# A change to a kernel

A Trainium2 kernel in raw Bass. Each change is traced through the code before it is run; then its result is given, and at the end why.

## The kernel

This version passes the check below. Parts that the changes do not touch are left out, as marked.

~~~python
from contextlib import ExitStack
from math import log, pi
import numpy as np
import concourse.bass as bass
from concourse import mybir
LAYERS = (0, 1, 2, 3, 4, 5, 6, 7)
F32 = mybir.dt.float32
BF16 = mybir.dt.bfloat16
F16 = mybir.dt.float16
I32 = mybir.dt.int32
ALU = mybir.AluOpType
ACT = mybir.ActivationFunctionType
AXX = mybir.AxisListType.X
P = 128
B, S, D = 4, 1024, 128
NT = B * S // P
GROUP = 4
GT = GROUP * P
# ... lines 19 to 23 left out
        self.eng, self.sem, self.n = eng, sem, 0
    def do(self, ins):
        ins.then_inc(self.sem, 1)
        self.n += 1
    def sync(self):
        self.eng.wait_ge(self.sem, self.n)
    def step(self, ins):
        self.do(ins)
        self.sync()
    def restart(self):
        if self.n:
            self.sync()
            self.eng.sem_clear(self.sem)
        self.n = 0
class Core:
    def __init__(self, nc, ctx, dram):
        self.nc, self.ctx, self.dram = nc, ctx, dram
# ... lines 41 to 44 left out
        self.XT = self.sb("XT", [P, B * S])
        self.ident = self.sb("ident", [P, P])
        self.ident16 = self.sb("ident16", [P, P], BF16)
        self.mhalf = self.sb("mhalf", [P, P])
        self.ones_row = self.sb("ones_row", [1, P])
        self.psum = ctx.enter_context(nc.psum_tensor("psum", [P, 8, 512], F32))
# ... lines 51 to 56 left out
    def sb(self, name, shape, dt=F32, ctx=None):
        return (ctx or self.ctx).enter_context(self.nc.sbuf_tensor(name, shape, dt))
    def sem(self, name):
        if self.layer_sems is None:
            return self.ctx.enter_context(self.nc.semaphore(name))
        self.layer_sems.append(self.sem_ctx.enter_context(self.nc.semaphore(name)))
        return self.layer_sems[-1]
# ... lines 64 to 76 left out
def layer_norm(k, tag, twice=False, affine=None, affine_in=None, place=None):
# ... lines 78 to 86 left out
    ctx = k.layer_ctx
# ... lines 88 to 96 left out
    halves = [slice(h * NT // 2, (h + 1) * NT // 2) for h in range(2)]
# ... lines 98 to 100 left out
        for at in halves:
# ... lines 102 to 143 left out
    def scalar(a):
# ... lines 145 to 155 left out
        for g in range(NG):
# ... lines 157 to 160 left out
            dst = k.XT[:, g * GT:(g + 1) * GT]
# ... lines 162 to 173 left out
    k.add(vector=vector, tensor=tensor, scalar=scalar, gpsimd=gpsimd)
# ... lines 175 to 182 left out
    last = count // 2 - 1
# ... lines 184 to 186 left out
def sine_ffn(k):
    nc, d, ctx = k.nc, k.dram, k.layer_ctx
# ... lines 189 to 193 left out
    b2 = k.sb("sf_b2", [1, GT], ctx=ctx)
# ... lines 195 to 200 left out
    w_in, own, pre, presin, coef_in = (k.sem(f"sf_{n}") for n in ("w_in", "own", "pre", "presin", "coef_in"))
# ... lines 202 to 217 left out
        body(0, 0, 0, first=True)
# ... lines 219 to 257 left out
        def body(n, i, g, first=False):
# ... lines 259 to 280 left out
    def scalar(a):
# ... lines 282 to 288 left out
        def take_sine(n, g, f):
            a.wait_ge(frac[f], n + 1)
            a.wait_ge(gated[f], n + 1)
            nc.scalar.activation(sn[f][:, :], r[f][:, :], ACT.Sin, scale=6.283185).then_inc(sine[f], 1)
# ... lines 293 to 295 left out
        def body(n, i, g, first=False):
# ... lines 297 to 327 left out
    k.add(sync=sync, vector=vector, scalar=scalar, tensor=tensor)
def delta_net(k):
    nc, d, ctx = k.nc, k.dram, k.layer_ctx
    H = d["L0_attn_Wb"].shape[1]
    HD = D // H
    C = P // B
    HC = C // 2
    NCH = S // C
    Q = 4
# ... lines 337 to 352 stand in the diff
        at = arena[:, place[0]:place[0] + size]
# ... lines 354 to 399 stand in the diff
    var_in, root_in, norm_in, aff_in, om_in, back_in, x_in = map(sem, ("var_in", "root_in", "norm_in", "aff_in", "om_in", "back_in", "x_in"))
    layer = k.layers
    XTc = k.XT[:, :].rearrange("p (c b t) -> p c b t", c=NCH, b=B)
    xt = layer_norm(k, "dn", place=lambda i, g: XTc[:, g * (NCH // 2):(g + 1) * (NCH // 2), bass.ds(i, 1), :].rearrange("p c o t -> p c (o t)"))
    bank = lambda n: k.psum[:, n, :]
    WS, XB = 4, 7
    def sync(s):
        if layer:
# ... lines 408 to 428 stand in the diff
            s.dma_start(macro(Tt[m % 2]), of_macro(tst, m)).then_inc(t_loaded[m % 2], 16)
# ... lines 430 to 436 stand in the diff
            for b in range(B):
                dst = om[b, m * P:(m + 1) * P, :].rearrange("(q t) e -> t q e", q=Q)
                s.dma_start(dst, O[m % 2][b * C:(b + 1) * C, :, :]).then_inc(om_in, 16)
            s.wait_ge(om_in, B * 16 * (m + 1))
            if m >= 2:
                s.wait_ge(x_in, m - 1)
            s.dma_start(back[m % 2], om[:, m * P:(m + 1) * P, :].rearrange("b p e -> p b e")).then_inc(back_in, 16)
# ... lines 444 to 477 stand in the diff
            if y == 0:
                t.wait_ge(t_loaded[m % 2], 16 * (m // 2 + 1))
                if c:
                    t.wait_ge(wt_out, c)
# ... lines 482 to 488 stand in the diff
        def turn_w(c):
            t.wait_ge(xa_out, c + 1)
            nc.tensor.transpose(k.psum[:, XB, 2 * D:3 * D], X[c % 3][:, 0, :], k.ident[:, :]).then_inc(wt_in, 1)
# ... lines 492 to 499 left out
        def to_state(c, y):
            m, q = c // Q, c % Q
            t.wait_ge(v_in, 2 * c + y + 1)
            if q == 0 and y == 0:
                t.wait_ge(km_in, 2 * (m + 1))
# ... lines 505 to 517 left out
        def present(c, y):
# ... lines 519 to 522 left out
                    t.wait_ge(p_loaded[m % 2], 16 * (m // 2 + 1))
            for h in range(y * HP, (y + 1) * HP):
# ... lines 525 to 531 stand in the diff
        t.wait_ge(w_in, 64)
        for g in range(2):
            t.wait_ge(xt[g], NG // 2 + 1)
        for m in range(M + 2):
# ... lines 536 to 547 stand in the diff
            turn_w(c) if c == 0 else None
        for c in range(NCH):
# ... lines 550 to 559 left out
            if c < NCH - 2:
                solved_part(c + 2, 0)
            to_state(c, 1)
            if c < NCH - 2:
                solved_part(c + 2, 1)
        for y in range(2):
# ... lines 566 to 614 stand in the diff
                a.wait_ge(v_in, 2 * (c - 2))
            nc.scalar.copy(X[c % 3].rearrange("p y (h e) -> p h y e", h=H),
                           k.psum[:, XB, 0:2 * D].rearrange("p (h y e) -> p h y e", h=H, y=2)).then_inc(xa_out, 1)
        def turned(c):
# ... lines 619 to 621 left out
            nc.scalar.copy(Wt[c % 2], k.psum[:, XB, 2 * D:3 * D]).then_inc(wt_out, 1)
        def outputs(m):
# ... lines 624 to 626 left out
            nc.scalar.copy(O[m % 2].rearrange("p q e -> p (q e)"), bank(5 + m % 2)).then_inc(o_out, 1)
        solution(0)
# ... lines 629 to 634 stand in the diff
                outputs(c // Q - 1)
            if c < NCH - 2:
                solution(c + 2)
# ... lines 638 to 694 stand in the diff
        def affine(m):
            o = O[m % 2]
            p.wait_ge(norm_in, m + 1)
            c_.step(nc.gpsimd.tensor_tensor(o, o, lnw[:, :].unsqueeze(1).to_broadcast([P, Q, D]), ALU.mult))
            c_.step(nc.gpsimd.tensor_tensor(o, o, lnb[:, :].unsqueeze(1).to_broadcast([P, Q, D]), ALU.add))
            c_.restart()
            p.sem_inc(aff_in, 1)
        def add(m):
            p.wait_ge(back_in, 16 * (m + 1))
            xs = k.X[:, :, :].rearrange("p (b m) e -> p b m e", b=B)[:, :, m, :]
            nc.gpsimd.tensor_tensor(xs, xs, back[m % 2], ALU.add).then_inc(x_in, 1)
        half_keys(0)
        half_keys(1)
        for m in range(M):
            roots(m)
            affine(m)
            if m < M - 2:
# ... lines 712 to 714 left out
        add(M - 1)
        p.wait_ge(x_in, M)
# ... lines 717 to 759 stand in the diff
                v.wait_ge(xa_out, c + 1)
            nc.vector.tensor_tensor(V[y], X[c % 3][:, 1, :], k.psum[:, WS, 0:D], ALU.subtract).then_inc(v_in, 1)
# ... lines 762 to 767 left out
        def join(c, y):
            if y == 0:
# ... lines 770 to 772 left out
                nc.vector.tensor_scalar(Vs[c % 2], V[0], upper_half[:, 0:1], None, ALU.mult).then_inc(low_v, 1)
# ... lines 774 to 776 left out
            nc.vector.scalar_tensor_tensor(Vs[c % 2], V[1], upper_half[:, 1:2], Vs[c % 2], ALU.mult, ALU.add).then_inc(vs_in, 1)
# ... lines 778 to 790 left out
        def normalise(m):
            z = m % 2
            v.wait_ge(root_in, m + 1)
            for q in range(Q):
                c_.do(nc.vector.tensor_scalar(O[z][:, q, :], O[z][:, q, :], mv[z][:, q, 0:1], root[z][:, q:q + 1], ALU.subtract, ALU.mult))
# ... lines 796 to 813 stand in the diff
                if c >= Q and c % Q == 2 and y == 0:
                    normalise(c // Q - 1)
        measure(M - 1)
        normalise(M - 1)
    k.add(sync=sync, vector=vector, scalar=scalar, tensor=tensor, gpsimd=gpsimd)
def channel_mix(k):
    nc, d, ctx = k.nc, k.dram, k.layer_ctx
# ... lines 821 to 823 left out
    part = [k.sb(f"cm_part{q}", [P, GT], ctx=ctx) for q in range(2)]
# ... lines 825 to 829 left out
    w_in, own, a_own = (k.sem(f"cm_{n}") for n in ("w_in", "own", "a_own"))
    mix_in = [k.sem(f"cm_mix_in{g}") for g in range(2)]
    rk = [k.free_sem(f"cm_rk{g}") for g in range(2)]
    acted = [k.free_sem(f"cm_acted{g}") for g in range(2)]
# ... lines 834 to 837 left out
    def sync(s):
        if layer:
            s.wait_ge(k.layer_done, layer)
        for dst, src in ((wr, "cm_wr"), (wk, "cm_wk"), (wv, "cm_wv"), (mu, "cm_mu")):
            s.dma_start(dst[:, :], d[src]).then_inc(w_in, 16)
# ... lines 843 to 909 left out
    k.add(sync=sync, vector=vector, scalar=scalar, tensor=tensor)
def dense_experts(k):
    nc, d, ctx = k.nc, k.dram, k.layer_ctx
# ... lines 913 to 919 left out
    lg, pr, w = (k.sb(f"de_{n}", [P, NT, E], ctx=ctx) for n in ("lg", "pr", "w"))
# ... lines 921 to 923 left out
    w_in, own, centred, exped, weighed, a_own = (k.sem(f"de_{n}") for n in ("w_in", "own", "centred", "exped", "weighed", "a_own"))
# ... lines 925 to 940 left out
        for dst, src in ((gw, "L1_ffn_gate_w"), (gb, "de_gb"), (ew, "de_ew"), (eb, "L1_ffn_expert_b")):
# ... lines 942 to 1012 left out
    def vector(v):
# ... lines 1014 to 1021 left out
        wide = lambda x: x[:, :].unsqueeze(2).to_broadcast([P, NT, E])
# ... lines 1023 to 1063 left out
    k.add(sync=sync, vector=vector, scalar=scalar, tensor=tensor, gpsimd=gpsimd)
def test_time_mlp(k):
    nc, d, ctx = k.nc, k.dram, k.layer_ctx
# ... lines 1067 to 1069 left out
    T = P // B
    NCH = S // T
    SWEEPS = 3
    R = 3 * P
# ... lines 1074 to 1092 left out
    b1, b2 = ws[:, D:D + 1], ws[:, D + 1:D + 2]
    bank = lambda n: k.psum[:, n, :]
    PREP, HB, PB, YB, QB, DB, TB, WB = range(8)
    w_in = k.sem("tt_w_in")
# ... lines 1097 to 1102 left out
        for dst, src in ((wkv, "L1_attn_W_KV"), (wq, "L1_attn_W_Q"), (w0, "tt_w0"), (earlier, "tt_earlier"), (ones, "tt_ones")):
# ... lines 1104 to 1322 left out
    q_psum, hq, sq, a_q, yq = ([k.sem(f"tt_{n}{g}") for g in range(2)] for n in ("q_psum", "hq", "sq", "a_q", "yq"))
# ... lines 1324 to 1386 left out
    k.add(sync=sync, vector=vector, scalar=scalar, tensor=tensor, gpsimd=gpsimd)
# ... lines 1388 to 1390 left out
    def of(self, per, add=0, by=1):
# ... lines 1392 to 1396 left out
def attention(k, tag, H, HD, blocked):
    nc, d, ctx = k.nc, k.dram, k.layer_ctx
# ... lines 1399 to 1401 left out
    NTB = S // P
# ... lines 1403 to 1420 left out
    parts = {n: [k.sb(f"{tag}_p{n}{g}", [P, 3, GT], BF16, ctx=ctx) for g in range(2)] for n in "qk"}
# ... lines 1422 to 1439 left out
    stk = {n: nc.dram_tensor(f"{tag}_{n}stk", (N, KR, S), BF16, kind="Internal").ap() for n in "qk"}
    bank = lambda n: k.psum[:, n, :]
# ... lines 1442 to 1444 left out
    w_in, ready, own, p_own, v_done = map(mk, ("w_in", "ready", "own", "p_own", "v_done"))
# ... lines 1446 to 1456 left out
    if blocked:
        xt = layer_norm(k, tag)
        n_w = 4
        O = k.XT
# ... lines 1461 to 1466 left out
    def heads(eng, body):
        for c in range(first_heads):
            body(Head(0, c), c)
        with eng.Fori(0, rounds) as i:
            for c in range(first_heads, first_heads + 3):
                body(Head(i, c), None)
        for c in range(N - last_heads, N):
            body(Head(0, c), c)
    def ring(n, at):
        which = 0 if n.c == 0 and at < 10 else -1
        slot = (17 * n.c + at + which) % 3
        back = 17 * n.c + at + which - 3
# ... lines 1479 to 1486 left out
    def sync(s):
# ... lines 1488 to 1500 left out
        with s.Fori(0, B) as i:
            for g in range(2):
                s.wait_ge(split[g], i + 1)
                k.plain(s)
                for n in "qk":
                    for blk, part in enumerate(order[n]):
                        dst = stk[n][bass.ds(i * H, H), blk * HD:(blk + 1) * HD, g * GT:(g + 1) * GT]
# ... lines 1508 to 1511 left out
        def load(n):
            b = n.c % 3
            for t_, dst in (("q", qs), ("k", ks)):
                src = stk[t_][bass.ds(n.of(1), 1), :, :].rearrange("n r s -> (n r) s")
# ... lines 1516 to 1536 left out
    def tensor(t):
# ... lines 1538 to 1567 left out
        def key_scores(n, x_, h):
            b = n.c % 3
            slot, wait = ring(n, 2 * x_ + h + (x_ >= 5))
            if wait:
                t.wait_ge(*wait)
                k.plain(t)
            nc.tensor.matmul(bank(4 + slot), ks[b][K0:P, x_ * P:(x_ + 1) * P], qs[b][K0:P, h * HALF:(h + 1) * HALF],
                             start=True, stop=True).then_inc(st_in[h], 1)
# ... lines 1576 to 1598 left out
        def body(n, c):
            for x_ in range(NTB):
                if x_ == 0:
                    t.wait_ge(m_in[n.c % 3], n.third(48, 49))
                lead = n.at((x_ + LEAD) // NTB)
                r = (x_ + LEAD) % NTB
                ahead = c is None or lead.c < N
# ... lines 1606 to 1614 stand in the diff
                    values(n, (x_ - 3) // 2)
                if x_ == 4 and c != 0:
                    turn_out(n.at(-1), (n, 10))
        for R in range(LEAD):
            n = Head(0, R // NTB)
            if R % NTB == 0:
# ... lines 1621 to 1626 left out
    def scalar(a):
        with a.Fori(0, B) as i:
            for g in range(2):
# ... lines 1630 to 1632 left out
                for z, n in enumerate("qk"):
                    if blocked:
                        nc.scalar.copy(parts[n][g][:, 0, :], bank(3 * g + z)).then_inc(upper_in[g], 1)
                    else:
                        nc.scalar.activation(parts[n][g][:, 0, :], bank(3 * g + z), ACT.Identity, bias=bias[:, z:z + 1]).then_inc(upper_in[g], 1)
                a.wait_ge(rest_in[g], i + 2)
                k.plain(a)
                for n in "qk":
                    nc.scalar.copy(parts[n][g][:, 1, :], rest[n][g][:, :]).then_inc(middle_in[g], 1)
        def take_out(n):
# ... lines 1643 to 1646 left out
            nc.scalar.copy(oT[n.c % 3][:, :], bank(VB)).then_inc(oT_in, 1)
        def body(n, c):
            for x_ in range(NTB):
                for h in range(2):
                    slot, _ = ring(n, 2 * x_ + h + (x_ >= 5))
                    a.wait_ge(st_in[h], n.of(8, x_ + 1))
                    if c != 0 and x_ % 2 == 0 and h == 0:
                        a.wait_ge(pv, n.of(4, x_ // 2 - 3))
                    nc.scalar.activation(pt[2 * x_ + h][:, :], bank(4 + slot), ACT.Exp, scale=SCALE).then_inc(pt_in, 1)
# ... lines 1656 to 1670 left out
        c_ = Chain(p, p_own)
# ... lines 1672 to 1731 left out
    def vector(v):
        c_ = Chain(v, own)
# ... lines 1734 to 1740 left out
        with v.Fori(0, B) as i:
            for g in range(2):
                v.wait_ge(projected[g], i + 1)
                k.plain(v)
                src = bank(3 * g + 2).rearrange("p (m h e) -> p h m e", m=GROUP, h=H)
                dst = vall[:, bass.ds(i * H, H), g * GROUP:(g + 1) * GROUP, 0:HD]
# ... lines 1747 to 1763 left out
        def row_max(n, r):
# ... lines 1765 to 1772 left out
            src = k.psum[:, 2 * slot:2 * slot + 2, :].rearrange("p b s -> p (b s)")
# ... lines 1774 to 1788 left out
        def finish(n, at):
            g = n.c % 3
            slot, _ = ring(*at)
            osum = bank(4 + slot)[:, 0:NTB * V1].rearrange("p (r e) -> p r e", e=V1)
            v.wait_ge(turned, n.of(1, 2))
            if blocked:
# ... lines 1795 to 1798 left out
                dst = O[:, :].rearrange("p (r c) -> p r c", r=NTB)[:, :, bass.ds(n.of(HD), HD)]
            else:
# ... lines 1801 to 1804 left out
                dst = onorm[g][:, :, :]
# ... lines 1806 to 1819 left out
        for R in range(LEAD):
# ... lines 1821 to 1827 left out
    k.add(sync=sync, vector=vector, scalar=scalar, tensor=tensor, gpsimd=gpsimd)
    if blocked:
        project_out(k, tag, O, H, HD, all_done, 1)
def project_out(k, tag, O, H, HD, head_done, N):
    nc, d, ctx = k.nc, k.dram, k.layer_ctx
    NTB = S // P
# ... lines 1834 to 1836 left out
    w_in = k.sem(f"{tag}_ow_in")
# ... lines 1838 to 1887 left out
    k.add(sync=sync, vector=vector, scalar=scalar, tensor=tensor)
def routed_ffn(k):
    nc, d, ctx = k.nc, k.dram, k.layer_ctx
    E, _, HID = d["L3_ffn_w1"].shape
    G, KEEP, K = 4, 2, 2
    PAIR = NT * K
# ... lines 1894 to 1898 left out
    consts = k.sb("rf_consts", [P, G * G + E * E + PAIR + E * K * E + 2 + P], ctx=ctx)
# ... lines 1900 to 1904 left out
    tri4, tri8, pos, delta, half, ones = const(G * G), const(E * E), const(PAIR), const(E * K * E), const(2), const(P)
# ... lines 1906 to 1910 left out
    lg, pr, sc = (k.sb(f"rf_{n}", [P, NT, E], ctx=ctx) for n in ("lg", "pr", "sc"))
# ... lines 1912 to 1939 left out
    w_in, own, p_own, centred, exped, counted, counts, xg_in, table_ps, table_in, routed, zeroed, folded, hs_in, ht_ps, ht_in, last_ps = map(
        one, ("w_in", "own", "p_own", "centred", "exped", "counted", "counts", "xg_in", "table_ps", "table_in", "routed",
              "zeroed", "folded", "hs_in", "ht_ps", "ht_in", "last_ps"))
    staged, hid, sig, u_in, outp = pair("staged"), pair("hid"), pair("sig"), pair("u_in", True), pair("outp", True)
# ... lines 1944 to 1948 left out
    bank = lambda n: k.psum[:, n, :]
# ... lines 1950 to 1952 left out
        for dst, src in ((sw1, "rf_sw1"), (sw2, "rf_sw2"), (sw3, "rf_sw3"), (gw, "rf_gw"), (eb, "rf_eb"), (consts, "rf_consts")):
# ... lines 1954 to 2062 left out
    def vector(v):
# ... lines 2064 to 2086 left out
        wide = lambda x: x.unsqueeze(2).to_broadcast([P, NT, E])
# ... lines 2088 to 2101 left out
        flat = lambda x: x[:, :, :, :].rearrange("p n a b -> p n (a b)")
# ... lines 2103 to 2158 left out
    k.add(sync=sync, vector=vector, scalar=scalar, tensor=tensor, gpsimd=gpsimd)
BUILDERS = {7: routed_ffn, 4: lambda k: attention(k, "sa", 8, 16, False), 6: lambda k: attention(k, "ba", 16, 8, True),
            2: test_time_mlp, 3: dense_experts, 5: channel_mix, 0: delta_net, 1: sine_ffn}
def build(nc, dram, out):
    with ExitStack() as ctx:
        k = Core(nc, ctx, dram)
        stored = k.sem("stored")
        def halves(g):
            g.wait_ge(k.consts_in, 64)
            nc.gpsimd.tensor_copy(k.ident16[:, :], k.ident[:, :]).then_inc(k.ident16_in, 1)
        k.add(gpsimd=halves)
# ... lines 2170 to 2174 left out
        k.add(sync=load)
# ... lines 2176 to 2190 left out
        for n, which in enumerate(LAYERS):
# ... lines 2192 to 2211 left out
        k.add(sync=store)
        block = ctx.enter_context(nc.Block())
        @block.sync
        def _(s):
# ... lines 2216 to 2218 left out
        def _(t):
# ... lines 2220 to 2222 left out
        def _(a):
# ... lines 2224 to 2226 left out
        def _(v):
# ... lines 2228 to 2230 left out
        def _(g):
            for f in k.programs["gpsimd"]:
                f(g)
def lay_out(inputs):
# ... lines 2235 to 2239 left out
    col = lambda n: a[n].reshape(-1, P).T
    a["sf_cols"] = np.ascontiguousarray(np.stack([col("L0_ffn_b1"), col("L0_ffn_quantum_phases"),
                                                  col("L0_ffn_quantum_weights_real"), col("L0_ffn_quantum_weights_imag")], 1))
    a["sf_b2"] = np.tile(a["L0_ffn_b2"], GROUP)[None]
    a["dn_wqkv"] = np.concatenate([a[f"L0_attn_W{n}"] for n in "qkvb"], 1)
    a["dn_lnw"] = np.tile(a["L0_attn_ln_w"], (P, 1))
    a["dn_lnb"] = np.tile(a["L0_attn_ln_b"], (P, 1))
# ... lines 2247 to 2253 stand in the diff
    a["cm_mu"] = np.ascontiguousarray(np.stack([a["L2_ffn_mu_r"], a["L2_ffn_mu_k"]], 1))
    a["de_gb"] = np.tile(a["L1_ffn_gate_b"], GROUP)[None]
# ... lines 2256 to 2258 left out
    step = np.arange(P) % (P // B)
# ... lines 2260 to 2268 left out
    for tag, heads in (("sa", 8), ("ba", 16)):
        wide = D // heads + 1
# ... lines 2271 to 2274 left out
    E, G, K = 8, 4, 2
# ... lines 2276 to 2281 left out
    before = lambda n: np.tile((np.arange(n)[None, :] < np.arange(n)[:, None]).astype(f).reshape(-1), (P, 1))
# ... lines 2283 to 2285 left out
    half = np.stack([np.arange(P) < P // 2, np.arange(P) >= P // 2], 1)
# ... lines 2287 to 2300 left out
~~~

## The check

Each version is built for the chip and then run in the instruction-level simulator with its race detector on. The run must end, and the outputs must be finite and agree with the reference within bounds. A version can fail by a data race, a semaphore race, a deadlock, NaN or inf, wrong values, a read of memory that it has not written, or a refusal by the build. The simulator fills memory that was never written with NaN and refuses most reads of bytes that still belong to an earlier tile.

## Change 1, to the kernel above

~~~diff
--- before.py
+++ after.py
@@ -337,16 +337,20 @@
     M = NCH // Q
     HP = H // 2
     W = H * C
-    BLK = 2 * H
+    NB = M // 2
+    NC8 = NCH // NB
     wqkv = k.sb("dn_wqkv", [P, 3 * D + H], ctx=ctx)
     lnw = k.sb("dn_lnw", [P, D], ctx=ctx)
     lnb = k.sb("dn_lnb", [P, D], ctx=ctx)
-    consts = k.sb("dn_consts", [P, 2 * C + D + 4], ctx=ctx)
-    causal, own_heads = consts[:, 0:2 * C], consts[:, 2 * C:2 * C + D]
-    parity, upper_half = consts[:, 2 * C + D:2 * C + D + 2], consts[:, 2 * C + D + 2:2 * C + D + 4]
+    consts = k.sb("dn_consts", [P, C + D + 6], ctx=ctx)
+    causal, own_heads = consts[:, 0:C], consts[:, C:C + D]
+    parity, upper_half, upper_lane = (consts[:, C + D + 2 * j:C + D + 2 * j + 2] for j in range(3))
     R = k.sb("dn_R", [P, NCH, 2, D], ctx=ctx)
     QK = k.sb("dn_QK", [P, NCH, B, 2, C], ctx=ctx)
-    arena = k.sb("dn_arena", [P, C * W + 2 * BLK * HC * HC + BLK * (HC - 1) * (HC - 1)], ctx=ctx)
+    unit = k.XT[:, :].rearrange("p (c e) -> p c e", c=NCH)
+    SPACE = 2 * (2 * 2 * D + Q * D + 2 * Q * P + Q * W + Q * W // 2) + HC * HP * C + HP * (HC - 1) ** 2 + 2 * HP * HC * HC + \
+        2 * (2 * Q * W + 2 * Q * D + D + B * D + 2 * D) + 3 * 2 * D
+    arena = k.sb("dn_arena", [P, SPACE], ctx=ctx)
     place = [0]
     def take(*shape):
         size = int(np.prod(shape))
@@ -354,46 +358,45 @@
         place[0] += size
         names = "abcde"[:len(shape)]
         return at.rearrange(f"p ({' '.join(names)}) -> p {' '.join(names)}", **{n: s for n, s in zip(names, shape)}) if len(shape) > 1 else at
-    lanes = take(C, H, C)
-    L, Tl = take(BLK, HC, HC), take(BLK, HC, HC)
-    prod = take(BLK * (HC - 1) * (HC - 1))
-    place[0] = C * W
     sq, sig = [take(2, D) for _ in range(2)], [take(2, D) for _ in range(2)]
-    vs = take(2, D)
-    kpar = [take(Q, P) for _ in range(2)]
-    Pst, KKst = [take(Q, H, C) for _ in range(2)], [take(Q, H, C) for _ in range(2)]
-    place[0] = C * W
+    kraw = [take(Q, D) for _ in range(2)]
+    kpar = [take(Q, B, 2, C) for _ in range(2)]
+    place[0] = 0
+    back, O = [take(B, D) for _ in range(2)], [take(Q, D) for _ in range(2)]
+    place[0] = 2 * (2 * 2 * D + Q * D + 2 * Q * P)
+    Pst, KKst = [take(Q * B // 2, HP, C) for _ in range(2)], [take(Q * B // 2, HP, HC) for _ in range(2)]
+    L, Tl = take(HC, HP, HC), take(HC, HP, HC)
+    T32 = take(HC, HP, C)
+    prod = take(HP * (HC - 1) ** 2)
     Tt, Pm = [take(Q, H, C) for _ in range(2)], [take(Q, H, C) for _ in range(2)]
     Km = [[take(Q, D) for _ in range(2)] for _ in range(2)]
     X = [take(2, D) for _ in range(3)]
     Wt = [take(P) for _ in range(2)]
     state = [take(B, D) for _ in range(2)]
     V, Vs = [take(D) for _ in range(2)], [take(D) for _ in range(2)]
-    O, back = [take(Q, D) for _ in range(2)], [take(B, D) for _ in range(2)]
-    beta = [k.sb(f"dn_beta{z}", [P, 2 * H], ctx=ctx) for z in range(2)]
-    ss = [k.sb(f"dn_ss{z}", [P, 2 * H], ctx=ctx) for z in range(2)]
-    kscale = k.sb("dn_kscale", [P, 2 * H], ctx=ctx)
-    vscale = k.sb("dn_vscale", [P, 2 * H], ctx=ctx)
-    half = k.sb("dn_half", [P, 2 * H], ctx=ctx)
+    assert place[0] <= SPACE, (place[0], SPACE)
+    beta = [k.sb(f"dn_beta{z}", [P, Q, H], ctx=ctx) for z in range(2)]
+    ss = [k.sb(f"dn_ss{z}", [P, Q, H], ctx=ctx) for z in range(2)]
     stats = k.sb("dn_stats2", [P, Q, 6], ctx=ctx)
     mv = [k.sb(f"dn_mv2{z}", [P, Q, 2], ctx=ctx) for z in range(2)]
     var = k.sb("dn_var", [P, Q], ctx=ctx)
     root = [k.sb(f"dn_root2{z}", [P, Q], ctx=ctx) for z in range(2)]
     om = nc.dram_tensor("dn_om", (B, S, D), F32, kind="Internal").ap()
-    kst = nc.dram_tensor("dn_kst", (NCH, P, W), F32, kind="Internal").ap()
-    pst = nc.dram_tensor("dn_pst", (NCH, P, W), F32, kind="Internal").ap()
-    tst = nc.dram_tensor("dn_tst", (NCH, P, W), F32, kind="Internal").ap()
-    by_lane = lambda x: x.rearrange("c (b j) e -> (c b) (j e)", b=B)
-    of_macro = lambda x, m: x[m * Q:(m + 1) * Q, :, :].rearrange("q p e -> p q e")
+    kst = nc.dram_tensor("dn_kst", (NB, 2, NC8, B, C, HP * HC), F32, kind="Internal").ap()
+    pst = nc.dram_tensor("dn_pst", (NCH, B, C, 2, HP * C), F32, kind="Internal").ap()
+    tst = nc.dram_tensor("dn_tst", (NCH, B, C, 2, HP * C), F32, kind="Internal").ap()
+    of_macro = lambda x, m: x[m * Q:(m + 1) * Q].rearrange("q b t z e -> (b t) q (z e)")
     macro = lambda x: x.rearrange("p q h t -> p q (h t)")
+    head = lambda h: h % 2 * HP + h // 2
     sem = lambda n: k.sem(f"dn_{n}")
     w_in, own, p_own = map(sem, ("w_in", "own", "p_own"))
-    tok_in, tok_free, acted, ss_in, scale_in, r_in = map(sem, ("tok_in", "tok_free", "acted", "ss_in", "scale_in", "r_in"))
-    qt_in, qt_out, kt_in, kt_out = map(sem, ("qt_in", "qt_out", "kt_in", "kt_out"))
-    kpar_in, gram_in, kk_in, p_in = map(sem, ("kpar_in", "gram_in", "kk_in", "p_in"))
+    tok_in, vs_done, acted, ss_in, pow_in = map(sem, ("tok_in", "vs_done", "acted", "ss_in", "pow_in"))
+    unit_in, bk_in, bv_in = map(sem, ("unit_in", "bk_in", "bv_in"))
+    qt_in, qt_out, kt_in, kt_out, kb_turned, kb_out = map(sem, ("qt_in", "qt_out", "kt_in", "kt_out", "kb_turned", "kb_out"))
+    gram_in, kk_low, kk_in, p_in = map(sem, ("gram_in", "kk_low", "kk_in", "p_in"))
     k_stored, p_stored, lanes_in = map(sem, ("k_stored", "p_stored", "lanes_in"))
-    l_in, clear_in, t_in, tx_in = map(sem, ("l_in", "clear_in", "t_in", "tx_in"))
-    t_stored = [sem(f"t_stored{m}") for m in range(M)]
+    clear_in, t_in, tx_in = map(sem, ("clear_in", "t_in", "tx_in"))
+    t_stored = [sem(f"t_stored{g}") for g in range(NB)]
     t_loaded, p_loaded = [sem(f"t_loaded{z}") for z in range(2)], [sem(f"p_loaded{z}") for z in range(2)]
     km_in, xa_in, xa_out, wt_in, wt_out, qs_done, pv_done = map(sem, ("km_in", "xa_in", "xa_out", "wt_in", "wt_out", "qs_done", "pv_done"))
     ws_in, v_in, s_in, state_in, low_v, vs_in, o_out = map(sem, ("ws_in", "v_in", "s_in", "state_in", "low_v", "vs_in", "o_out"))
@@ -408,21 +411,32 @@
             s.wait_ge(k.layer_done, layer)
         for dst, src in ((wqkv, "dn_wqkv"), (lnw, "dn_lnw"), (lnb, "dn_lnb"), (consts, "dn_consts")):
             s.dma_start(dst[:, :], d[src]).then_inc(w_in, 16)
+        def store_t(g):
+            s.wait_ge(tx_in, 2 * (g + 1))
+            for z in range(2):
+                dst = tst[g * NC8:(g + 1) * NC8, :, :, z, :].rearrange("c b (y t) e -> (c b y) t e", y=2)
+                s.dma_start(dst, T32[z * (P // 2):(z + 1) * (P // 2), :, :, :].rearrange("p t h s -> p t (h s)")).then_inc(t_stored[g], 16)
         for m in range(M):
-            s.wait_ge(kk_in, 2 * (m + 1))
-            s.dma_start(of_macro(kst, m), macro(KKst[m % 2])).then_inc(k_stored, 16)
-            s.wait_ge(p_in, 4 * (m + 1))
-            s.dma_start(of_macro(pst, m), macro(Pst[m % 2])).then_inc(p_stored, 16)
-            s.wait_ge(k_stored, 16 * (m + 1))
-            some = slice(m * Q * B, (m + 1) * Q * B)
-            s.dma_start(lanes[some, :, :, :].rearrange("p j h t -> p (j h t)"), by_lane(kst)[some, :]).then_inc(lanes_in, 16)
-            s.wait_ge(p_stored, 16 * (m + 1))
-        s.wait_ge(tx_in, 2)
-        for m in range(M):
-            some = slice(m * Q * B, (m + 1) * Q * B)
-            s.dma_start(by_lane(tst)[some, :], lanes[some, :, :, :].rearrange("p j h t -> p (j h t)")).then_inc(t_stored[m], 16)
+            g, at = m // 2, slice(m % 2 * Q, (m % 2 + 1) * Q)
+            rows = [(b2, z, slice(b2 * P // 2 + z * C, b2 * P // 2 + (z + 1) * C)) for b2 in range(2) for z in range(2)]
+            s.wait_ge(kk_in, 4 * (m + 1))
+            for b2, z, part in rows:
+                dst = kst[g, z, at, b2::2, :, :].rearrange("q a t e -> t q a e")
+                s.dma_start(dst, KKst[m % 2][part, :, :, :].rearrange("p (q a) h t -> p q a (h t)", q=Q)).then_inc(k_stored, 16)
+            s.wait_ge(p_in, 2 * (m + 1))
+            for b2, z, part in rows:
+                dst = pst[m * Q:(m + 1) * Q, b2::2, :, z, :].rearrange("q a t e -> t q a e")
+                s.dma_start(dst, Pst[m % 2][part, :, :, :].rearrange("p (q a) h t -> p q a (h t)", q=Q)).then_inc(p_stored, 16)
+            if m % 2:
+                s.wait_ge(k_stored, 64 * (m + 1))
+                if g:
+                    s.wait_ge(t_in, g)
+                s.dma_start(L.rearrange("p t h s -> p (t h s)"), kst[g].rearrange("z c b (y t) e -> (z c b y) (t e)", y=2)).then_inc(lanes_in, 16)
+            elif m >= 4:
+                store_t(m // 2 - 2)
+        s.wait_ge(p_stored, 64 * M)
         def load(m):
-            s.wait_ge(t_stored[m], 16)
+            s.wait_ge(t_stored[m // 2], 32)
             if m >= 2:
                 s.wait_ge(xa_out, Q * (m - 1))
                 s.wait_ge(pv_done, Q * (m - 1))
@@ -430,7 +444,10 @@
             s.dma_start(macro(Pm[m % 2]), of_macro(pst, m)).then_inc(p_loaded[m % 2], 16)
         load(0)
         load(1)
+        store_t(NB - 2)
         for m in range(M):
+            if m == M - 4:
+                store_t(NB - 1)
             if m < M - 2:
                 load(m + 2)
             s.wait_ge(aff_in, m + 1)
@@ -444,34 +461,47 @@
     def tensor(t):
         def token_products(u):
             if u:
-                t.wait_ge(tok_free, u)
+                t.wait_ge(vs_done, u)
+                t.wait_ge(acted, 4 * u)
             for q in range(2):
                 last = nc.tensor.matmul(k.psum[:, q, 0:2 * D + H], k.XT[:, (2 * u + q) * P:(2 * u + q + 1) * P], wqkv[:, D:3 * D + H],
                                         start=True, stop=True)
             last.then_inc(tok_in, 1)
         def queries(m):
-            if m:
+            if m >= 2:
+                t.wait_ge(kb_out, m - 1)
+            elif m:
                 t.wait_ge(qt_out, m)
             nc.tensor.matmul(bank(2), wqkv[:, 0:D], k.XT[:, m * GT:(m + 1) * GT], start=True, stop=True).then_inc(qt_in, 1)
         def turn_keys(m):
-            t.wait_ge(r_in, 4 * (m + 1))
+            t.wait_ge(unit_in, m + 1)
             if m:
-                t.wait_ge(kt_out, m)
+                t.wait_ge(kt_out, 2 * m)
             for q in range(Q):
-                last = nc.tensor.transpose(k.psum[:, 3, q * P:(q + 1) * P], R[:, Q * m + q, 0, :], k.ident[:, :])
+                last = nc.tensor.transpose(k.psum[:, 3, q * P:(q + 1) * P], unit[:, Q * m + q, :], k.ident[:, :])
             last.then_inc(kt_in, 1)
+            t.wait_ge(bk_in, m + 1)
+            t.wait_ge(qt_out, min(m + 2, M))
+            if m == M - 1:
+                t.wait_ge(kb_out, m)
+            for q in range(Q):
+                last = nc.tensor.transpose(k.psum[:, 2, q * P:(q + 1) * P], R[:, Q * m + q, 0, :], k.ident[:, :])
+            last.then_inc(kb_turned, 1)
         def gram(m):
-            t.wait_ge(kpar_in, 2 * (m + 1))
+            t.wait_ge(kt_out, 2 * (m + 1))
+            t.wait_ge(kb_out, m + 1)
+            t.wait_ge(qt_out, m + 1)
             if m:
-                t.wait_ge(p_in, 4 * m)
+                t.wait_ge(p_in, 2 * m)
+                t.wait_ge(kk_in, 4 * m)
             for q in range(Q):
-                for z in range(2):
+                for b in range(B):
                     for hp in range(HP):
                         rows = slice(hp * C, (hp + 1) * C)
-                        for b in range(B):
-                            out = k.psum[b * C:(b + 1) * C, 4 + hp, :].rearrange("p (y x) -> p y x", y=2)
-                            last = nc.tensor.matmul(out[:, :, (2 * q + z) * C:(2 * q + z + 1) * C], kpar[z][rows, q, b * C:(b + 1) * C],
-                                                    QK[rows, Q * m + q, b, :, :], start=True, stop=True)
+                        col = (q * B // 2 + b // 2) * 2 * C
+                        last = nc.tensor.matmul(k.psum[b % 2 * (P // 2):(b % 2 + 1) * (P // 2), 4 + hp, col:col + 2 * C],
+                                                kpar[m % 2][rows, q, b, :, :].rearrange("p z t -> p (z t)"),
+                                                QK[rows, Q * m + q, b, :, :].rearrange("p y t -> p (y t)"), start=True, stop=True)
             last.then_inc(gram_in, 1)
         def solved_part(c, y):
             m, q = c // Q, c % Q
@@ -482,7 +512,7 @@
             for h in range(y * HP, (y + 1) * HP):
                 for b in range(B):
                     at = slice(b * C, (b + 1) * C)
-                    last = nc.tensor.matmul(k.psum[at, XB, 2 * h * HD:2 * (h + 1) * HD], Tt[m % 2][at, q, h, :],
+                    last = nc.tensor.matmul(k.psum[at, XB, 2 * h * HD:2 * (h + 1) * HD], Tt[m % 2][at, q, head(h), :],
                                             R[at, c, :, h * HD:(h + 1) * HD], start=True, stop=True)
             if y:
                 last.then_inc(xa_in, 1)
@@ -525,7 +555,7 @@
                 for b in range(B):
                     at = slice(b * C, (b + 1) * C)
                     col = q * D + h * HD
-                    last = nc.tensor.matmul(k.psum[at, 5 + m % 2, col:col + HD], Pm[m % 2][at, q, h, :], Vs[c % 2][at, h * HD:(h + 1) * HD],
+                    last = nc.tensor.matmul(k.psum[at, 5 + m % 2, col:col + HD], Pm[m % 2][at, q, head(h), :], Vs[c % 2][at, h * HD:(h + 1) * HD],
                                             start=False, stop=True, skip_group_check=True)
             if y:
                 last.then_inc(pv_done, 1)
@@ -536,12 +566,15 @@
             if m < M:
                 token_products(2 * m)
                 queries(m)
+            if m >= 2:
+                gram(m - 2)
+            if m < M:
                 token_products(2 * m + 1)
             if 1 <= m <= M:
                 turn_keys(m - 1)
-            if m >= 2:
-                gram(m - 2)
-        t.wait_ge(p_in, 4 * M)
+        t.wait_ge(p_in, 2 * M)
+        t.wait_ge(kk_in, 4 * M)
+        t.wait_ge(bv_in, M)
         for c in range(2):
             for y in range(2):
                 solved_part(c, y)
@@ -566,49 +599,59 @@
             present(NCH - 1, y)
     def scalar(a):
         def act(u):
-            z = u % 2
+            z, m, two = u % 2, u // 2, slice(u % 2 * 2, u % 2 * 2 + 2)
             a.wait_ge(tok_in, u + 1)
             if u >= 2:
-                a.wait_ge(r_in, 2 * (u - 1))
+                a.wait_ge(vs_done, u - 1)
+                a.wait_ge(ss_in, u - 1)
+            if m >= 2:
+                a.wait_ge(bk_in, m - 1)
+                a.wait_ge(bv_in, m - 1)
             nc.scalar.activation(sq[z], k.psum[:, 0:2, 0:D], ACT.Square).then_inc(acted, 1)
-            nc.scalar.activation(beta[z][:, :].rearrange("p (q h) -> p q h", q=2), k.psum[:, 0:2, 2 * D:2 * D + H], ACT.Sigmoid).then_inc(acted, 1)
             nc.scalar.activation(sig[z], k.psum[:, 0:2, D:2 * D], ACT.Sigmoid).then_inc(acted, 1)
+            nc.scalar.activation(beta[m % 2][:, two, :], k.psum[:, 0:2, 2 * D:2 * D + H], ACT.Sigmoid).then_inc(acted, 1)
+            nc.scalar.copy(kraw[m % 2][:, two, :], k.psum[:, 0:2, 0:D]).then_inc(acted, 1)
         def queries(m):
             a.wait_ge(qt_in, m + 1)
             nc.scalar.copy(QK[:, Q * m:Q * (m + 1), :, 0, :].rearrange("p q b t -> p (q b) t"),
                            bank(2).rearrange("p (a t) -> p a t", t=C)).then_inc(qt_out, 1)
         def keys(m):
             a.wait_ge(kt_in, m + 1)
+            if m >= 2:
+                a.wait_ge(gram_in, m - 1)
+            for z in range(2):
+                nc.scalar.activation(kpar[m % 2][:, :, :, z, :].rearrange("p q b t -> p (q b) t"),
+                                     bank(3).rearrange("p (a t) -> p a t", t=C), ACT.Copy, scale=parity[:, z:z + 1]).then_inc(kt_out, 1)
+            a.wait_ge(kb_turned, m + 1)
             nc.scalar.copy(QK[:, Q * m:Q * (m + 1), :, 1, :].rearrange("p q b t -> p (q b) t"),
-                           bank(3).rearrange("p (a t) -> p a t", t=C)).then_inc(kt_out, 1)
-        def gram_out(m):
+                           bank(2).rearrange("p (a t) -> p a t", t=C)).then_inc(kb_out, 1)
+        def gram_low(m):
             a.wait_ge(gram_in, m + 1)
             if m >= 2:
-                a.wait_ge(k_stored, 16 * (m - 1))
+                a.wait_ge(k_stored, 64 * (m - 1))
             for y in range(2):
-                src = k.psum[:, 4 + 2 * y:6 + 2 * y, 2 * P:4 * P].rearrange("p g (q x) -> p g q x", q=Q)
-                dst = KKst[m % 2][:, :, y * HP:(y + 1) * HP, :].rearrange("p q (g z) t -> p g q (z t)", g=2)
-                nc.scalar.copy(dst, src).then_inc(kk_in, 1)
+                src = k.psum[:, 4 + 2 * y:6 + 2 * y, :].rearrange("p g (a e x) -> p g a e x", e=2, x=C)[:, :, :, 1, 0:HC]
+                dst = KKst[m % 2][:, :, 2 * y:2 * y + 2, :].rearrange("p a g t -> p g a t")
+                nc.scalar.activation(dst, src, ACT.Copy, scale=upper_half[:, 0:1]).then_inc(kk_low, 1)
+        def widen(g):
+            a.wait_ge(t_in, g + 1)
+            if g:
+                a.wait_ge(t_stored[g - 1], 32)
+            for y in range(2):
+                nc.scalar.activation(T32[:, :, :, y * HC:(y + 1) * HC], Tl, ACT.Copy, scale=upper_lane[:, y:y + 1]).then_inc(tx_in, 1)
+        a.wait_ge(w_in, 64)
         for m in range(M + 2):
             if m < M:
                 act(2 * m)
                 queries(m)
+            if m >= 2:
+                gram_low(m - 2)
+            if m < M:
                 act(2 * m + 1)
             if 1 <= m <= M:
                 keys(m - 1)
-            if m >= 2:
-                gram_out(m - 2)
-        a.wait_ge(lanes_in, 16 * M)
-        a.wait_ge(k_stored, 16 * M)
-        a.wait_ge(p_stored, 16 * M)
-        halves = lambda x: x.rearrange("p (y j) h (z t) -> p y j h z t", y=2, z=2)
-        blocks = lambda x: x.rearrange("p (y h) j t -> p y h j t", y=2)
-        for y in range(2):
-            nc.scalar.copy(blocks(L)[:, y, :, :, :], halves(lanes)[:, y, :, :, y, :].rearrange("p j h t -> p h j t")).then_inc(l_in, 1)
-        a.wait_ge(t_in, 1)
-        a.wait_ge(clear_in, 2)
-        for y in range(2):
-            nc.scalar.copy(halves(lanes)[:, y, :, :, y, :].rearrange("p j h t -> p h j t"), blocks(Tl)[:, y, :, :, :]).then_inc(tx_in, 1)
+            if m >= 6 and m % 2 == 0:
+                widen(m // 2 - 3)
         def solution(c):
             a.wait_ge(xa_in, c + 1)
             if c >= 3:
@@ -629,6 +672,10 @@
         turned(0)
         solution(1)
         for c in range(NCH):
+            if c == 1:
+                widen(NB - 2)
+            if c == HC + 4:
+                widen(NB - 1)
             if c < NCH - 1:
                 turned(c + 1)
             if c and c % Q == 0:
@@ -638,57 +685,30 @@
         outputs(M - 1)
     def gpsimd(p):
         c_ = Chain(p, p_own)
-        c_.step(nc.gpsimd.memset(half[:, :], 0.5))
-        c_.restart()
-        p.wait_ge(w_in, 64)
-        def scales(u):
-            z = u % 2
-            p.wait_ge(ss_in, u + 1)
-            if u:
-                p.wait_ge(r_in, 2 * u)
-            c_.do(nc.gpsimd.tensor_scalar(ss[z][:, :], ss[z][:, :], 1e-24, None, ALU.max))
-            c_.step(nc.gpsimd.tensor_scalar(beta[z][:, :], beta[z][:, :], 1e-37, None, ALU.max))
-            c_.do(nc.gpsimd.tensor_tensor(ss[z][:, :], ss[z][:, :], k.mhalf[:, 0:2 * H], ALU.pow))
-            c_.step(nc.gpsimd.tensor_tensor(vscale[:, :], beta[z][:, :], half[:, :], ALU.pow))
-            c_.step(nc.gpsimd.tensor_tensor(kscale[:, :], ss[z][:, :], vscale[:, :], ALU.mult))
-            c_.restart()
-            p.sem_inc(scale_in, 1)
-        def halves(m):
-            p.wait_ge(kt_out, m + 1)
-            if m:
-                p.wait_ge(gram_in, m)
-            for z in range(2):
-                src = QK[:, Q * m:Q * (m + 1), :, 1, :].rearrange("p q b t -> p (q b) t")
-                nc.gpsimd.tensor_scalar(kpar[z].rearrange("p q (b t) -> p (q b) t", b=B), src, parity[:, z:z + 1], None,
-                                        ALU.mult).then_inc(kpar_in, 1)
-        for m in range(M + 1):
-            if m < M:
-                scales(2 * m)
-            if m >= 1:
-                halves(m - 1)
-            if m < M:
-                scales(2 * m + 1)
-        p.wait_ge(k_stored, 16 * M)
-        p.wait_ge(p_stored, 16 * M)
-        p.wait_ge(gram_in, M)
-        flat = Tl.rearrange("p b j t -> p b (j t)")
+        flat = Tl.rearrange("p j h t -> p (j h t)")
         c_.step(nc.gpsimd.memset(flat, 0.0))
-        c_.step(nc.gpsimd.memset(flat[:, :, 0:HC * HC:HC + 1], 1.0))
+        for h in range(HP):
+            c_.do(nc.gpsimd.memset(flat[:, h * HC:h * HC + (HC - 1) * (HP * HC + 1) + 1:HP * HC + 1], 1.0))
         c_.restart()
         p.sem_inc(clear_in, 1)
-        p.wait_ge(l_in, 2)
-        c_.step(nc.gpsimd.memset(lanes.rearrange("p j h t -> p (j h t)"), 0.0))
-        c_.restart()
-        p.sem_inc(clear_in, 1)
-        p.wait_ge(tx_in, 2)
         c_.step(nc.gpsimd.memset(state[0], 0.0))
         c_.restart()
         p.sem_inc(state_in, 1)
+        def powers(m):
+            p.wait_ge(ss_in, 2 * (m + 1))
+            c_.step(nc.gpsimd.tensor_scalar(ss[m % 2][:, :, :], ss[m % 2][:, :, :], 1e-24, None, ALU.max))
+            c_.restart()
+            nc.gpsimd.tensor_tensor(ss[m % 2][:, :, :].rearrange("p q h -> p (q h)"), ss[m % 2][:, :, :].rearrange("p q h -> p (q h)"),
+                                    k.mhalf[:, 0:Q * H], ALU.pow).then_inc(pow_in, 1)
+        p.wait_ge(w_in, 64)
+        for m in range(M):
+            powers(m)
         def half_keys(m):
+            p.wait_ge(unit_in, m + 1)
             if m >= 2:
                 p.wait_ge(s_in, 2 * Q * (m - 1))
             for y in range(2):
-                nc.gpsimd.tensor_scalar(Km[m % 2][y], R[:, m * Q:(m + 1) * Q, 0, :], upper_half[:, y:y + 1], None, ALU.mult).then_inc(km_in, 1)
+                nc.gpsimd.tensor_scalar(Km[m % 2][y], unit[:, m * Q:(m + 1) * Q, :], upper_half[:, y:y + 1], None, ALU.mult).then_inc(km_in, 1)
         def roots(m):
             p.wait_ge(var_in, m + 1)
             nc.gpsimd.tensor_tensor(root[m % 2][:, :], var[:, :], k.mhalf[:, 0:Q], ALU.pow).then_inc(root_in, 1)
@@ -717,43 +737,57 @@
         p.sem_inc(k.layer_done, 1)
     def vector(v):
         c_ = Chain(v, own)
-        def scales(u):
-            z = u % 2
-            v.wait_ge(acted, 3 * (u + 1))
-            if u >= 2:
-                v.wait_ge(scale_in, u - 1)
-            nc.vector.tensor_reduce(ss[z][:, :], sq[z].rearrange("p q (h e) -> p (q h) e", h=H), AXX, ALU.add).then_inc(ss_in, 1)
-            if u:
-                v.wait_ge(r_in, 2 * u)
-            c_.step(nc.vector.tensor_tensor(vs, k.psum[:, 0:2, D:2 * D], sig[z], ALU.mult))
-            c_.restart()
-            v.wait_ge(scale_in, u + 1)
-            heads = lambda x: x.rearrange("p q (h e) -> p q h e", h=H)
-            wide = lambda x: x[:, :].rearrange("p (q h) -> p q h", q=2).unsqueeze(3).to_broadcast([P, 2, H, HD])
-            nc.vector.tensor_tensor(heads(R[:, 2 * u:2 * (u + 1), 0, :]), heads(k.psum[:, 0:2, 0:D]), wide(kscale), ALU.mult).then_inc(r_in, 1)
-            v.wait_ge(r_in, 2 * u + 1)
-            v.sem_inc(tok_free, 1)
-            nc.vector.tensor_tensor(heads(R[:, 2 * u:2 * (u + 1), 1, :]), heads(vs), wide(vscale), ALU.mult).then_inc(r_in, 1)
+        def sums(u):
+            z, m, two = u % 2, u // 2, slice(u % 2 * 2, u % 2 * 2 + 2)
+            v.wait_ge(acted, 4 * u + 1)
+            nc.vector.tensor_reduce(ss[m % 2][:, two, :], sq[z].rearrange("p q (h e) -> p q h e", h=H), AXX, ALU.add).then_inc(ss_in, 1)
+            v.wait_ge(acted, 4 * (u + 1))
+            nc.vector.tensor_tensor(R[:, 2 * u:2 * (u + 1), 1, :], k.psum[:, 0:2, D:2 * D], sig[z], ALU.mult).then_inc(vs_done, 1)
+        heads = lambda x: x.rearrange("p q (h e) -> p q h e", h=H)
+        wide = lambda x: x[:, :, :].unsqueeze(3).to_broadcast([P, Q, H, HD])
+        def scales(m):
+            at = slice(m * Q, (m + 1) * Q)
+            v.wait_ge(acted, 8 * (m + 1))
+            v.wait_ge(vs_done, 2 * (m + 1))
+            nc.vector.tensor_tensor(heads(R[:, at, 1, :]), heads(R[:, at, 1, :]), wide(beta[m % 2]), ALU.mult).then_inc(bv_in, 1)
+            v.wait_ge(pow_in, m + 1)
+            v.wait_ge(qt_in, m + 1)
+            nc.vector.tensor_tensor(heads(unit[:, at, :]), heads(kraw[m % 2]), wide(ss[m % 2]), ALU.mult).then_inc(unit_in, 1)
+            v.wait_ge(unit_in, m + 1)
+            nc.vector.tensor_tensor(heads(R[:, at, 0, :]), heads(unit[:, at, :]), wide(beta[m % 2]), ALU.mult).then_inc(bk_in, 1)
         def gram_out(m):
             if m >= 2:
-                v.wait_ge(p_stored, 16 * (m - 1))
+                v.wait_ge(p_stored, 64 * (m - 1))
             for y in range(2):
-                v.wait_ge(kk_in, 2 * m + y + 1)
+                v.wait_ge(kk_low, 2 * m + y + 1)
+                src = k.psum[:, 4 + 2 * y:6 + 2 * y, :].rearrange("p g (a e x) -> p g a e x", e=2, x=C)
                 for g in range(2):
-                    src = k.psum[:, 4 + 2 * y + g, 0:2 * P].rearrange("p (q x) -> p q x", q=Q)
-                    h = (2 * y + g) * 2
-                    nc.vector.tensor_tensor(Pst[m % 2][:, :, h:h + 2, :].rearrange("p q z t -> p q (z t)"), src,
-                                            causal.unsqueeze(1).to_broadcast([P, Q, 2 * C]), ALU.mult).then_inc(p_in, 1)
-        def inverse():
-            v.wait_ge(l_in, 2)
-            v.wait_ge(clear_in, 1)
-            v.wait_ge(p_stored, 16 * M)
-            for r in range(1, HC):
-                pr = prod[:, 0:BLK * r * r].rearrange("p (b j i) -> p b j i", b=BLK, j=r)
-                c_.step(nc.vector.tensor_tensor(pr, Tl[:, :, 0:r, 0:r], L[:, :, r, 0:r].unsqueeze(2).to_broadcast([P, BLK, r, r]), ALU.mult))
-                c_.step(nc.vector.tensor_reduce(Tl[:, :, 0:r, r], pr, AXX, ALU.add, negate=True))
+                    dst = KKst[m % 2][:, :, 2 * y + g, :]
+                    nc.vector.scalar_tensor_tensor(dst, src[:, g, :, 1, HC:C], upper_half[:, 1:2], dst, ALU.mult, ALU.add).then_inc(kk_in, 1)
+                dst = Pst[m % 2][:, :, 2 * y:2 * y + 2, :].rearrange("p a g t -> p g a t")
+                nc.vector.tensor_tensor(dst, src[:, :, :, 0, :], causal.unsqueeze(1).unsqueeze(1).to_broadcast([P, 2, Q * B // 2, C]),
+                                        ALU.mult).then_inc(p_in, 1)
+        over_heads = lambda x: x.rearrange("p j h t -> p h j t")
+        def solve(g, first, last):
+            if first == 1:
+                v.wait_ge(lanes_in, 16 * (g + 1))
+                if g:
+                    v.wait_ge(tx_in, 2 * g)
+                else:
+                    v.wait_ge(clear_in, 1)
+            for r in range(first, last + 1):
+                multiply(r)
+                add_up(r)
             c_.restart()
-            v.sem_inc(t_in, 1)
+            if last == HC - 1:
+                v.sem_inc(t_in, 1)
+        def multiply(r):
+            pr = prod[:, 0:HP * r * r].rearrange("p (h j i) -> p h j i", h=HP, j=r)
+            row = L[:, 0:r, :, r].rearrange("p i h -> p h i").unsqueeze(2).to_broadcast([P, HP, r, r])
+            c_.step(nc.vector.tensor_tensor(pr, over_heads(Tl)[:, :, 0:r, 0:r], row, ALU.mult))
+        def add_up(r):
+            pr = prod[:, 0:HP * r * r].rearrange("p (h j i) -> p h j i", h=HP, j=r)
+            c_.step(nc.vector.tensor_reduce(over_heads(Tl)[:, :, 0:r, r], pr, AXX, ALU.add, negate=True))
         def values(c, y):
             v.wait_ge(ws_in, 2 * c + y + 1)
             if y == 0:
@@ -796,18 +830,36 @@
             c_.restart()
             v.sem_inc(norm_in, 1)
         v.wait_ge(w_in, 64)
+        pieces = ((1, 9), (10, 12), (13, 14), (15, 15))
         for m in range(M + 2):
+            g = m // 2 - 2
             if m < M:
-                scales(2 * m)
-                scales(2 * m + 1)
+                sums(2 * m)
+            if g >= 0:
+                solve(g, *pieces[2 * (m % 2)])
             if m >= 2:
                 gram_out(m - 2)
-        inverse()
-        v.wait_ge(tx_in, 2)
+            if 1 <= m <= M:
+                scales(m - 1)
+            if m < M:
+                sums(2 * m + 1)
+            if g >= 0:
+                solve(g, *pieces[2 * (m % 2) + 1])
         for c in range(NCH):
+            r = c - 3
+            if r == 1:
+                v.wait_ge(lanes_in, 16 * NB)
+                v.wait_ge(tx_in, 2 * (NB - 1))
             for y in range(2):
                 values(c, y)
                 join(c, y)
+                if y == 0 and 0 < r < HC:
+                    multiply(r)
+                if y == 1 and 0 < r < HC:
+                    add_up(r)
+                    if r == HC - 1:
+                        c_.restart()
+                        v.sem_inc(t_in, 1)
                 keep(c, y)
                 if c >= Q and c % Q == 1 and y == 0:
                     measure(c // Q - 1)
@@ -1606,9 +1658,9 @@
                 if ahead and r == 0:
                     t.wait_ge(loaded[lead.c % 3], lead.third(32 * len(copies), 32 * len(copies)))
                 for h in range(2):
-                    key_scores(n, x_, h)
                     if ahead:
                         rows_scores(lead, r, h)
+                    key_scores(n, x_, h)
                 if x_ == 1 and c != 0:
                     values(n.at(-1), 3)
                 if x_ in (3, 5, 7):
@@ -2247,7 +2299,7 @@
     C, HD = P // B, D // a["L0_attn_Wb"].shape[1]
     r, x = (np.arange(P) % C)[:, None], np.arange(C)[None, :]
     p, col, two = np.arange(P)[:, None], np.arange(P)[None, :], np.arange(2)[None, :]
-    parts = [x >= r, x >= r, p // HD == col // HD, p // HD % 2 == two, p % C // (C // 2) == two]
+    parts = [x >= r, p // HD == col // HD, p // HD % 2 == two, p % C // (C // 2) == two, p % 2 == two]
     a["dn_consts"] = np.concatenate([np.asarray(m, f) for m in parts], 1)
     for n in ("r", "k", "v"):
         a[f"cm_w{n}"] = np.ascontiguousarray(a[f"L2_ffn_W_{n}"].T)
~~~

### Trace

1. Hunks in order.
 - Buffers: `consts` becomes C+D+6 wide; `unit` is a view of `k.XT`; the arena is re-laid; `beta` and `ss` become [P,Q,H]; `kst`, `pst`, `tst` get new shapes; many semaphores change.
 - sync: four stores per macro on `k_stored` and `p_stored`, one L load per pair of macros, `store_t`.
 - tensor: banks 0-1 for tokens, 2 for queries and turned beta keys, 3 for turned keys, 4-7 for gram; `head(h)` picks slices of Tt and Pm; gram moves earlier.
 - scalar: `act`, `keys`, `gram_low`, `widen`.
 - gpsimd: clears Tl, `powers`, `half_keys` from `unit`.
 - vector: `sums`, `scales`, `gram_out`, `solve` in pieces.
 - attention: `rows_scores` moves before `key_scores`.
 - lay_out: the parts of `dn_consts`.

2. Sizes. `rows = slice(hp * C, (hp + 1) * C)` with 128 feature rows gives HP=4, H=8, HD=16, C=32, HC=16, NCH=32, Q=4, M=8, NB=4, NC8=8. First arena block: sq 512, sig 512, kraw 1024, kpar 2048, so 4096, equal to `2 * (2 * 2 * D + Q * D + 2 * Q * P)`. Pst 2048 and KKst 1024 reach 7168; L and Tl 2048, T32 2048, prod 900 reach 12164; the rest is 4096+2048+768+256+1024+512=8704, ending at 20868. SPACE is 7168+2048+900+2048+7936+768=20868, so the assert holds. Growth is 884 floats, about 3.5 KB per partition, against smaller consts. The whole total needs lines that are left out.

3. Does `unit` destroy XT too early? `scales(m)` writes columns 512m to 512m+511. Their readers are token_products(2m), token_products(2m+1) and queries(m). `v.wait_ge(acted, 8 * (m + 1))` implies tok_in 2m+2, and `v.wait_ge(qt_in, m + 1)` covers the query product. Those two lines close it.

4. Is the algebra consistent? gram gives partition (z,t) and columns (y,t2): key t against query t2, and against beta-scaled key t2. L[i,h,r] is therefore beta_r k_r.k_i, and `multiply` uses Tl[j,i]*L[i,r] for i<r. Lane order (z c b y) has 2*8*4*2=128 rows with y=p%2, matching `p % 2 == two`. The head slot z*HP+hp is `head(h)`. The diagonal memset has step 65 from h*16, which is j*64+h*16+j. The lower zeros and the ones are never overwritten, so Tl needs no second clear. The values agree.

5. Bank 2: turn_keys(m) runs after queries(m+1) and waits `qt_out, min(m + 2, M)`; queries(m+2) waits kb_out m+1; turn_keys(7) waits kb_out 7. Bank 3 waits kt_out 2m. Banks 4-7 wait p_in 2m and kk_in 4m, and each bank receives one row tile only (4+hp with rows hp), so the row-tile collision described by the Trainium skill (PSUM — Partial Sum Buffer) does not arise. Vector reads banks 4-5 only after kk_low 2m+1, while Scalar is on 6-7.

6. Semaphore counts. Can `a.wait_ge(k_stored, 64 * (m - 1))` be met by mixed stores? At m=2 it asks for 64. Sync issues macro 1's four stores without having waited for macro 0's; the first wait is for 128. The Trainium skill (DMA: Bandwidth & Descriptors) says two DMAs in flight on one semaphore may fill each other's count. The same applies to `p_stored`, which sync no longer waits for per macro. This is a possible semaphore race. Whether the detector reports it on the simulated schedule is not settled by the printed lines.

7. Now the order of the four programs. First trips, m=0 and 1: act(0), queries(0), act(1) need tok_in 1, qt_in 1, tok_in 2. Tensor's token_products(1) waits vs_done 1 and acted 4, given by sums(0) and act(0). At m=1, scales(0) needs pow_in 1, for which gpsimd needs ss_in 2. Then unit_in 1 lets turn_keys(0) run, then keys(0). No wait points forward.

8. Middle, m=4 and 5: vector has g=0 and runs `solve(0, 1, 9)`. It waits lanes_in 16 and clear_in 1. Sync's load at its m=1 needs k_stored 128, from gram_out(1), which vector issued at m=3. That is available. At m=5 the piece (15,15) ends and gives t_in 1.

9. m=6, where solve and widen first meet. Vector order: sums(12); then g=1, `pieces[0]`=(1,9), so `solve(1, 1, 9)` with first==1 executes `v.wait_ge(lanes_in, 32)` and `v.wait_ge(tx_in, 2)`; only afterwards gram_out(4), scales(5), sums(13). Sync supplies lanes_in 32: at its m=3 it waits k_stored 256 and t_in 1, both met.

10. Who gives tx_in 2? Only `widen(0)`, in Scalar's m=6 trip. Scalar's order there: act(12), queries(6), gram_low(4), act(13), `keys(5)`, then `if m >= 6 and m % 2 == 0: widen(m // 2 - 3)`. act(12) needs vs_done 11, bk_in 5, bv_in 5: met by sums(10) and scales(4) at m=5. gram_low(4) needs gram_in 5: gram(4) needs kk_in 16 and p_in 8, met by gram_out(3). act(13) needs tok_in 14, hence vs_done 13 from sums(12): met. Scalar therefore reaches keys(5).

11. keys(5) starts with `a.wait_ge(kt_in, 6)`. kt_in 6 is the increment of turn_keys(5), at the end of Tensor's m=6 trip, which starts with `t.wait_ge(unit_in, 6)`. unit_in rises once per scales(m), and by the end of vector's m=5 trip scales(0) to scales(4) have given 5. The sixth is scales(5), in vector's m=6 trip after solve(1,...).

12. Does another path raise any of these? tx_in is incremented only inside widen, unit_in only inside scales, kt_in only inside turn_keys. Engine programs are issued in written order, and a wait holds everything behind it on that engine. The loop is: vector waits tx_in 2, Scalar waits kt_in 6, Tensor waits unit_in 6, vector owes unit_in 6. It depends on no timing.

13. Remaining places. half_keys waits unit_in and reads unscaled keys, consistent with step 4. The O and back aliases over kraw, sq and sig are written only after Tensor has passed bk_in 8, which follows the last kraw read. In attention the scores trade places; lines of `rows_scores` and `ring` are left out, so that swap cannot be fully closed, and it belongs to a later layer. ACT.Copy with a per-partition scale takes the [P,1] pointer form that the Trainium skill (ScalarE: Activation LUTs) describes for scale.

14. Weighing: the mixed counts on k_stored and p_stored are possible faults that depend on how overlap is judged. The three-engine cycle at m=6 in delta_net, the first layer, occurs on every schedule: Vector, Scalar and Tensor stop for good, and gpsimd and sync stop behind them. The forecast is a deadlock, with a semaphore race on the store counts as the lesser alternative.

Verdict before the run: it deadlocks (chance of passing: 3 in 100).

### Result

The version failed with a semaphore race.

~~~text
SemaphoreRace: Activation (I-9289) waits for semaphore $132 dn_k_stored >= 64, which can be met by SP (I-80) (incremented it to 16), SP (I-81) (incremented it to 32), SP (I-82) (incremented it to 48), SP (I-83) (incremented it to 64) and also by SP (I-90) (incremented it to 80), SP (I-91) (incremented it to 96), SP (I-92) (incremented it to 112), SP (I-93) (incremented it to 128): on hardware the wait may pass after either.
~~~

## Trying a fix

Step 6 found it: `gram_low(2)` waits `dn_k_stored >= 64` for macro 0 (I-80 to I-83), while macro 1's stores (I-90 to I-93) are neither ordered after that wait nor after those stores. `p_stored` is counted the same way and is split with it. Steps 9 to 12's cycle also needs mending.

~~~diff
--- before.py
+++ after.py
@@ -395,5 +395,6 @@
     qt_in, qt_out, kt_in, kt_out, kb_turned, kb_out = map(sem, ("qt_in", "qt_out", "kt_in", "kt_out", "kb_turned", "kb_out"))
     gram_in, kk_low, kk_in, p_in = map(sem, ("gram_in", "kk_low", "kk_in", "p_in"))
-    k_stored, p_stored, lanes_in = map(sem, ("k_stored", "p_stored", "lanes_in"))
+    k_stored, p_stored = [sem(f"k_stored{z}") for z in range(2)], [sem(f"p_stored{z}") for z in range(2)]
+    lanes_in = sem("lanes_in")
     clear_in, t_in, tx_in = map(sem, ("clear_in", "t_in", "tx_in"))
     t_stored = [sem(f"t_stored{g}") for g in range(NB)]
@@ -423,11 +424,12 @@
             for b2, z, part in rows:
                 dst = kst[g, z, at, b2::2, :, :].rearrange("q a t e -> t q a e")
-                s.dma_start(dst, KKst[m % 2][part, :, :, :].rearrange("p (q a) h t -> p q a (h t)", q=Q)).then_inc(k_stored, 16)
+                s.dma_start(dst, KKst[m % 2][part, :, :, :].rearrange("p (q a) h t -> p q a (h t)", q=Q)).then_inc(k_stored[m % 2], 16)
             s.wait_ge(p_in, 2 * (m + 1))
             for b2, z, part in rows:
                 dst = pst[m * Q:(m + 1) * Q, b2::2, :, z, :].rearrange("q a t e -> t q a e")
-                s.dma_start(dst, Pst[m % 2][part, :, :, :].rearrange("p (q a) h t -> p q a (h t)", q=Q)).then_inc(p_stored, 16)
+                s.dma_start(dst, Pst[m % 2][part, :, :, :].rearrange("p (q a) h t -> p q a (h t)", q=Q)).then_inc(p_stored[m % 2], 16)
             if m % 2:
-                s.wait_ge(k_stored, 64 * (m + 1))
+                for z in range(2):
+                    s.wait_ge(k_stored[z], 32 * (m + 1))
                 if g:
                     s.wait_ge(t_in, g)
@@ -435,5 +437,6 @@
             elif m >= 4:
                 store_t(m // 2 - 2)
-        s.wait_ge(p_stored, 64 * M)
+        for z in range(2):
+            s.wait_ge(p_stored[z], 32 * M)
         def load(m):
             s.wait_ge(t_stored[m // 2], 32)
@@ -629,5 +632,5 @@
             a.wait_ge(gram_in, m + 1)
             if m >= 2:
-                a.wait_ge(k_stored, 64 * (m - 1))
+                a.wait_ge(k_stored[m % 2], 64 * (m // 2))
             for y in range(2):
                 src = k.psum[:, 4 + 2 * y:6 + 2 * y, :].rearrange("p g (a e x) -> p g a e x", e=2, x=C)[:, :, :, 1, 0:HC]
@@ -642,4 +645,6 @@
         a.wait_ge(w_in, 64)
         for m in range(M + 2):
+            if m >= 6 and m % 2 == 0:
+                widen(m // 2 - 3)
             if m < M:
                 act(2 * m)
@@ -651,6 +656,4 @@
             if 1 <= m <= M:
                 keys(m - 1)
-            if m >= 6 and m % 2 == 0:
-                widen(m // 2 - 3)
         def solution(c):
             a.wait_ge(xa_in, c + 1)
@@ -758,5 +761,5 @@
         def gram_out(m):
             if m >= 2:
-                v.wait_ge(p_stored, 64 * (m - 1))
+                v.wait_ge(p_stored[m % 2], 64 * (m // 2))
             for y in range(2):
                 v.wait_ge(kk_low, 2 * m + y + 1)
~~~

Each parity's next stores follow `kk_in` or `p_in`, raised after the engine's wait on the previous ones, so no uncounted increment can meet it. `widen` at the head of trips 6 and 8 needs only `t_in` and `t_stored` from work already reachable, which breaks the cycle at both trips. The patch adds two semaphores, one more than before change 1. The swapped attention scores and left-out lines remain the main risk; passing is likelier than not. Chance of passing: 77 in 100.

The patched version passed the check.

The pass confirms that the patched version meets no race or deadlock in the simulator; it was not run on a chip. The parity semaphores cure the store race and order nothing further. Moving `widen` breaks the cycle of steps 9 to 12, but no run tested that hunk, or the `p_stored` one, alone. Scalar now waits for `t_in` before `act(12)` and for `t_in` and `t_stored[0]` before `gram_low(6)`.

## Why change 1 failed

An increment that a wait does not count is safe when it is ordered after the wait or after the increments counted; here macro 1's stores are ordered after neither. The message applies this rule. Before the change, `s.wait_ge(k_stored, 16 * (m + 1))` and its `p_stored` twin stood in every macro. A chip could be harmed: `gram_low(2)` could overwrite `KKst[0]` while a store still reads it (not run).

The trace in hindsight. Step 6 found the pair and the arithmetic, then left it as "not settled by the printed lines". Step 14 ranked it below the deadlock because the mixed counts "depend on how overlap is judged". That assumed a race must show on the simulated schedule. The printed code settles the question of order: nothing between the stores of macro 0 and macro 1 waits for completion. It also settles which comes first, since the raced wait stands in `gram_low(2)`, in the Scalar trip m=4, and the cycle in the trip m=6.

The cycle of steps 9 to 12 recounts correctly, but no run reached it: the failing run stopped at the race, and the patched version does not have the cycle. There `widen` opens the Scalar trip, and its `t_in` 1 comes from the Vector trip m=5.

To carry over. When the issuing queue's wait in each round is dropped, check for every intermediate wait whether a later round's increments of that semaphore are ordered after the wait, or after the increments that it counts. If they are ordered after neither, treat it as a likely semaphore race, ahead of a deadlock in a later trip.
